# Replacing per-instruction waits on matmuls in the edge loop with one drain and one hand-made semaphore per step

A Trainium2 kernel in Tile, reviewed for correctness before it was run.

## The reference

~~~python
import numpy as np
import jax
import jax.numpy as jnp
def _softmax(x, axis=-1):
    return jax.nn.softmax(x, axis=axis)
def _gelu(x):
    return jax.nn.gelu(x, approximate=True)
def _silu(x):
    return jax.nn.silu(x)
def _sigmoid(x):
    return jax.nn.sigmoid(x)
def _layernorm(x, axis=-1, eps=1e-05):
    m = jnp.mean(x, axis=axis, keepdims=True)
    v = jnp.var(x, axis=axis, keepdims=True)
    return (x - m) / jnp.sqrt(v + eps)
def _scatter_add(tgt, idx, src, axis=0):
    return tgt.at[idx].add(src)
def _segment_sum(src, seg, n):
    return jax.ops.segment_sum(src, seg, n)
kernel_name = 'mk_gnn_resnorm_d1_gnn_r8_98109c'
def setup_inputs(seed: int=0):
    np.random.seed(seed)
    _w = jnp.asarray
    def _rec_inputs():
        import jax
        import jax.numpy as jnp
        _gk = jax.random.key(seed)
        x = -8.776e-05 + 1 * jax.random.normal(jax.random.fold_in(_gk, 1), (12500, 128), jnp.float32)
        src = jax.random.randint(jax.random.fold_in(_gk, 2), (400000,), 0, 12500, jnp.int32)
        dst = jnp.minimum((12500 * jax.random.uniform(jax.random.fold_in(_gk, 3), (400000,)) ** 2.0).astype(jnp.int32), 99999)
        _o = jnp.argsort(dst, stable=True)
        src = src[_o]
        dst = dst[_o]
        edge_weight = jax.random.uniform(jax.random.fold_in(_gk, 12), (400000,), jnp.float32, 0.0, 12)
        return (x, src, dst, edge_weight)
    x, src, dst, edge_weight = _rec_inputs()
    def _L0_gnn_setup():
        import jax, jax.numpy as jnp
        import numpy as np
        import math
        N_ATOMS = 5000
        HIDDEN = 128
        NUM_RBF = 50
        CUTOFF = 10.0
        N_EDGES = 80000
        key = jax.random.key(seed)
        ks = jax.random.split(key, 12)
        s = lambda fan_in: 1.0 / np.sqrt(fan_in)
        inp = {'h': jax.random.normal(ks[0], (N_ATOMS, HIDDEN), dtype=jnp.float32), 'edge_index': jax.random.randint(ks[1], (2, N_EDGES), 0, N_ATOMS, dtype=jnp.int64), 'distances': jax.random.uniform(ks[2], (N_EDGES,), dtype=jnp.float32) * 12.0, 'fw1': jax.random.uniform(ks[3], (NUM_RBF, HIDDEN), jnp.float32, -s(NUM_RBF), s(NUM_RBF)), 'fb1': jnp.zeros((HIDDEN,), jnp.float32), 'fw2': jax.random.uniform(ks[4], (HIDDEN, HIDDEN), jnp.float32, -s(HIDDEN), s(HIDDEN)), 'fb2': jnp.zeros((HIDDEN,), jnp.float32), 'pw': jax.random.uniform(ks[5], (HIDDEN, HIDDEN), jnp.float32, -s(HIDDEN), s(HIDDEN)), 'pb': jnp.zeros((HIDDEN,), jnp.float32), 'mw1': jax.random.uniform(ks[6], (HIDDEN, HIDDEN), jnp.float32, -s(HIDDEN), s(HIDDEN)), 'mb1': jnp.zeros((HIDDEN,), jnp.float32), 'mw2': jax.random.uniform(ks[7], (HIDDEN, HIDDEN), jnp.float32, -s(HIDDEN), s(HIDDEN)), 'mb2': jnp.zeros((HIDDEN,), jnp.float32)}
        return inp
    _L0_gnn_all = _L0_gnn_setup()
    _L0_gnn_in = {k: v for k, v in _L0_gnn_all.items() if k in ('fw1', 'fb1', 'fw2', 'fb2', 'pw', 'pb', 'mw1', 'mb1', 'mw2', 'mb2')}
    del _L0_gnn_all
    return {'x': x, 'src': src, 'dst': dst, 'edge_weight': edge_weight, 'L0_gnn_fw1': _L0_gnn_in['fw1'], 'L0_gnn_fb1': _L0_gnn_in['fb1'], 'L0_gnn_fw2': _L0_gnn_in['fw2'], 'L0_gnn_fb2': _L0_gnn_in['fb2'], 'L0_gnn_pw': _L0_gnn_in['pw'], 'L0_gnn_pb': _L0_gnn_in['pb'], 'L0_gnn_mw1': _L0_gnn_in['mw1'], 'L0_gnn_mb1': _L0_gnn_in['mb1'], 'L0_gnn_mw2': _L0_gnn_in['mw2'], 'L0_gnn_mb2': _L0_gnn_in['mb2']}
def reference(x, src, dst, edge_weight, L0_gnn_fw1, L0_gnn_fb1, L0_gnn_fw2, L0_gnn_fb2, L0_gnn_pw, L0_gnn_pb, L0_gnn_mw1, L0_gnn_mb1, L0_gnn_mw2, L0_gnn_mb2):
    import jax
    import jax.numpy as jnp
    def _L0_gnn_ref(h, edge_index, distances, fw1, fb1, fw2, fb2, pw, pb, mw1, mb1, mw2, mb2):
        import jax, jax.numpy as jnp
        import numpy as np
        import math
        N_ATOMS = 5000
        HIDDEN = 128
        NUM_RBF = 50
        CUTOFF = 10.0
        N_EDGES = 80000
        src, dst = (edge_index[0], edge_index[1])
        num_atoms = h.shape[0]
        width = CUTOFF / NUM_RBF * 0.5
        centers = jnp.linspace(0.0, CUTOFF, NUM_RBF)
        rbf = jnp.exp(-(distances[:, None] - centers) ** 2 / (2.0 * width * width))
        cut = 0.5 * (jnp.cos(jnp.pi * distances / CUTOFF) + 1.0) * (distances <= CUTOFF).astype(h.dtype)
        W = (jax.nn.silu(rbf @ fw1 + fb1) @ fw2 + fb2) * cut[:, None]
        messages = (h[src] @ pw + pb) * W
        agg = jax.ops.segment_sum(messages, dst, num_segments=num_atoms)
        return h + (jax.nn.silu(agg @ mw1 + mb1) @ mw2 + mb2)
    edge_index = jnp.stack([src, dst])
    x = _layernorm(x + _L0_gnn_ref(x, edge_index, edge_weight, L0_gnn_fw1, L0_gnn_fb1, L0_gnn_fw2, L0_gnn_fb2, L0_gnn_pw, L0_gnn_pb, L0_gnn_mw1, L0_gnn_mb1, L0_gnn_mw2, L0_gnn_mb2), axis=-1)
    return x
_drawn_inputs = setup_inputs
def setup_inputs(seed=0):
    import zlib
    import numpy as np
    out = dict(_drawn_inputs(seed))
    spreads = {'L0_gnn_fb1': (0.0, 0.8),
     'L0_gnn_fb2': (0.0, 0.346),
     'L0_gnn_pb': (0.0, 0.432),
     'L0_gnn_mb1': (0.0, 0.512),
     'L0_gnn_mb2': (0.0, 0.1)}
    factors = {'edge_weight': 4.688, 'L0_gnn_fw1': 8.0, 'L0_gnn_fw2': 7.36, 'L0_gnn_pw': 3.245}
    for name, (base, spread) in spreads.items():
        noise = np.random.default_rng([zlib.crc32(name.encode()), seed]).standard_normal(out[name].shape)
        drawn = base * np.exp(spread * noise) if base else spread * noise
        out[name] = jnp.asarray(drawn.astype(out[name].dtype))
    for name, factor in factors.items():
        out[name] = (out[name] * factor).astype(out[name].dtype)
    return out
~~~

## The kernel before

This version passed the check below.

Parts that the change does not touch are left out, as marked.

~~~python
import math
from contextlib import ExitStack
import concourse.bass as bass
import concourse.tile as tile
from concourse import mybir
from concourse.bass import ds
from concourse.masks import make_identity
from concourse._compat import with_exitstack
from concourse.expressions import smin
F32 = mybir.dt.float32
BF16 = mybir.dt.bfloat16
I32 = mybir.dt.int32
U8 = mybir.dt.uint8
AF = mybir.ActivationFunctionType
OP = mybir.AluOpType
AX = mybir.AxisListType
PSUM = bass.MemoryType.PSUM
DRAM = bass.MemoryType.DRAM
P = 128
CUTOFF = 10.0
NUM_RBF = 50
KR = NUM_RBF + 1
LN_EPS = 1e-5
W = 128
WIDE_0 = 128
WIDTHS = (56, 56, 80, 112, 80, 104, 128)
QT = 4
QE = QT * P
WS = 500
SB = 14
RB = 8
ROWS = (309, 256, 512, 512, 512, 512, 512)
CAPS = (84, 72, 136, 136, 136, 136, 136)
QB = (0, 13, 24, 46, 69, 91, 114, 141)
NC_ = len(QB) - 1
WIDE_C = 4
NQ = QB[-1]
NL = 139
AHEAD = 3
AHEAD_X = 7
FROM_X = 12
EARLY_X = 3
REST_AT = 1
FIRST_AT = 2
MORE_US = 1.5
GOT = 13
X_BUFS = 8
MASK_0 = 4
LATER = 63, (0, 1, 2, 3, 8, 9, 10, 11, 12)
OTHERS = 4, 5, 6, 7
OWN_4 = 66
DIRECT = 32
FIRST = 16
LISTS = 5
PACE = ((2, 17), (3, 26), (4, 36), (5, 54), (7, 95), (9, 125), (10, 144), (12, 170), (18, 250), (24, 324), (30, 373), (36, 458), (42, 544), (48, 612), (54, 691), (60, 754), (66, 826), (72, 902), (78, 982), (84, 1071), (90, 1139), (96, 1218), (102, 1306), (108, 1357), (114, 1414), (120, 1461), (126, 1518), (132, 1580), (138, 1646), (139, 1666))
VECTORS = ("TensorScalarPtr", "TensorTensor", "CopyPredicated", "TensorReduce", "TensorCopy",
           "BNStats")
SPILL = 4
OWN_0 = dict(length=0, two=1, part=2, f_src=3, f_dl=3, mark=5, f_cut=4, inside=1)
CLEARED = 3000
CLEAR_Q = 28
CLEAR_C = 2
PACK_US = 1.5
EARLY_US = 7
BY_SP = BY_ACT = SINGLY = ()
WERE = 22, 36, 45, 62, 67, 68, 86, 100, 102, 113, 124, 134, 135
A_ROW = 0.58
A_ROW_LATE = 0.42
AT_ONCE = 32
ACT_AT_ONCE = 16
HIDE = (3, 2, 4)
FROM_BANK = 3
LATE_0 = 4.0
DONE = (0.162, 4.9, 2.0, 1.3)
LAST = {264: 11264, 268: 11520, 270: 11776, 274: 12032, 276: 12288}
TAIL = {80: 4, 84: 4, 88: 2, 90: 2, 92: 2, 94: 2, 96: 2}
LOAD_AT = {80: 12, 84: 11, 88: 10, 90: 9}
NODES = 70
@with_exitstack
def kernel_body(
# ... lines 81 to 88 left out
    fw2: bass.AP,
    fb2: bass.AP,
    pw: bass.AP,
    pb: bass.AP,
# ... lines 93 to 97 left out
):
    nc = tc.nc
    N, H = x.shape
    E = src.shape[0]
    R_MAX = max(ROWS)
    NT = -(-N // P)
    NP = 2 * NQ
    MW = 2 * (NQ * QE + QE)
    CLEAR = (0, 128 * P, 384 * P, MW)
# ... lines 107 to 111 left out
    keep = ctx.enter_context(tc.tile_pool(name="keep", bufs=1))
    dram = ctx.enter_context(tc.tile_pool(name="dram", bufs=1, space=DRAM))
    work = ctx.enter_context(tc.tile_pool(name="work", bufs=2))
    ps = ctx.enter_context(tc.tile_pool(name="ps", bufs=2, space=PSUM))
    x_sb, loaded = {}, [0]
    to_store = []
    def store():
        while to_store:
            t0, y, eng = to_store.pop(0)
            node_dma(t0, y, out, True, eng=eng)
    def load_x(t0, n=None):
        store()
        t = x4_sb[loaded[0] % X_BUFS]
        loaded[0] += 1
        assert t0 in x_sb or all(y is not t for y in x_sb.values())
        node_dma(t0, t, x, False, n)
        x_sb[t0] = t
    def rows(t0, n=None):
        n = n or TAIL.get(t0, 4)
        return [min(P, N - t * P) for t in range(t0, min(t0 + n, NT))]
    def alike(r):
# ... lines 133 to 136 left out
    def in_turn(v, n):
        return v.rearrange("f (t p) -> f t p", p=P) if n % P == 0 else v
    def node_dma(t0, sb, dr, store, n=None, eng=nc.sync, at=None):
        for a, m, k in alike(rows(t0, n)):
            d = dr[ds((t0 + a) * P if at is None or a else at, m * k)].rearrange("(p t) f -> p t f", p=k)
            s = sb[:k, a:a + m]
            eng.dma_start(d, s) if store else eng.dma_start(s, d)
    raw = {}
    def load_rows(c):
        raw[c] = []
        of = (("r_src", src, I32), ("r_d", edge_weight, I32), ("r_dst", dst, I32))
        for name, ap, dt in of if c == 0 else of[1:] + of[:1]:
            t = work.tile([P, R_MAX], dt, name=name, bufs=2)[:, :ROWS[c]]
# ... lines 150 to 155 left out
    ident = keep.tile([P, P], F32, name="ident")
    make_identity(nc, ident)
    quad_sb = [keep.tile([P, QT, H], F32, name=f"quad{k}") for k in range(GOT)]
    x4_sb = [keep.tile([P, QT, H], F32, name=f"x4{k}") for k in range(X_BUFS)]
# ... lines 160 to 162 left out
    part_i = keep.tile([P, 1], I32, name="part_i")
    nc.gpsimd.iota(part_i, pattern=[[0, 1]], base=0, channel_multiplier=1)
    zero_i = keep.tile([P, 376], I32, name="zero_i")
    packed = dram.tile([LISTS, MW], I32, name="packed")
    def clear_packed(k, eng):
        a, b = CLEAR[k:k + 2]
        for i in range(LISTS if k == 0 else 3):
            v = packed[i, a:b].rearrange("(p w) -> p w", p=P)
            for w0 in range(0, (b - a) // P, 376):
                n = min(376, (b - a) // P - w0)
                eng.dma_start(v[:, w0:w0 + n], zero_i[:, :n])
    aggT = keep.tile([P, N], F32, name="aggT")
    to_clear = [(n0, min(n0 + WS, N)) for n0 in range(0, N, WS)]
    def clear(pieces=1, to=N):
        while pieces and to_clear and to_clear[0][0] < to:
            a, b = to_clear.pop(0)
            nc.scalar.activation(aggT[:, a:b], iota_n[:, :b - a], AF.Copy, scale=0.0)
            pieces -= 1
    def row(ap):
        return ap.rearrange("(o f) -> o f", o=1)
    def load(name, shape, ap, eng=nc.sync):
        t = keep.tile(shape, F32, name=name)
        eng.dma_start(t, ap)
        return t
    def load_bias(name, ap, eng=nc.sync):
        return load(name + "_f", [96, H], row(ap).to_broadcast([96, H]), eng)
    load_rows(0)
# ... lines 190 to 193 left out
    w1_sb = keep.tile([P, 2, H], F32, name="w1_sb")
    fb2_f, mb1_f, mb2_f = (keep.tile([96, H], F32, name=k) for k in ("fb2_f", "mb1_f", "mb2_f"))
    fw2_sb, mw1_sb, mw2_sb = (keep.tile([H, H], F32, name=k)
# ... lines 197 to 202 left out
    eps = keep.tile([P, 1], F32, name="eps")
    part_f = keep.tile([P, 1], F32, name="part_f")
    nc.vector.memset(eps, LN_EPS)
    half_pi = keep.tile([P, 1], F32, name="half_pi")
    nc.vector.memset(half_pi, math.pi / 2)
    warm = keep.tile([P, 1], F32, name="warm")
    nc.scalar.copy(warm, half_pi)
    ones = keep.tile([P, P], F32, name="ones")
    nc.vector.memset(ones, 1.0)
    ones_b = keep.tile([96, QE], BF16, name="ones_b")
    nc.vector.memset(ones_b, 1.0)
    bias_b = {}
    for name in ("pb", "fb2", "mb1", "mb2"):
        bias_b[name] = keep.tile([96, 4, H], BF16, name=name + "_b")
    for name in ("pb", "fb2", "mb1", "mb2"):
        nc.vector.memset(bias_b[name], 0.0)
    took = keep.tile([P, NC_ + 1], F32, name="took")
    nc.vector.memset(took, 0.0)
    low = keep.tile([P, NC_ + 1], F32, name="low")
    nc.vector.memset(low, 0.0)
    nc.vector.tensor_copy(part_f, part_i)
    iota_n = keep.tile([P, WS], F32, name="iota_n")
# ... lines 225 to 229 left out
    even = keep.tile([64, 64], F32, name="even")
    before = keep.tile([P, P], F32, name="before")
    nc.vector.tensor_scalar(before, iota_n[:, :P], part_f, None, op0=OP.is_gt)
    FIRST_W = 2 * DIRECT * P
    turns, end = (keep.tile([P, 1], F32, name=k) for k in ("turns", "end"))
    side_of = {}
    def sides(n, v=nc.gpsimd):
        side = side_of[n] = keep.tile([P, 1], F32, name=f"side{n}")
# ... lines 238 to 246 left out
    k_f, rbf_scale, rbf_bias = (keep.tile([P, 1], F32, name=k)
# ... lines 248 to 255 left out
    def part_of(name, t, k, less=True):
        p = work.tile([96, H], BF16, name=f"part{k}", bufs=1)
# ... lines 258 to 262 left out
        return lambda: nc.vector.tensor_sub(t, t, p)
    def rows_times(to, lT, w, bias_b, r):
        for a, c, m in alike(r):
            nc.tensor.matmul(to[:m, a:a + c, :], ones_b[:, :m], bias_b[:, :c, :], start=True,
# ... lines 267 to 270 left out
    srci = keep.tile([P, NP, 2], I32, name="srci")
    cut = keep.tile([P, NP, 2], F32, name="cut")
    dl = keep.tile([P, NP, 2], F32, name="dl")
    base_i = keep.tile([1, NP], I32, name="base_i")
    cnt = keep.tile([P, NC_], F32, name="cnt")
    span = keep.tile([P, NC_], F32, name="span")
    run = keep.tile([P, 1], F32, name="run")
    bad_i = keep.tile([1, 3], I32, name="bad_i")
    late_f = keep.tile([P, NC_], F32, name="late_f")
    nc.vector.memset(late_f, 0.0)
    lim = keep.tile([64, NC_], F32, name="lim")
    def shift_of(c):
        return DONE[1 if c < 2 else 2 if c < WIDE_C else 3]
    def limits(v):
# ... lines 285 to 287 left out
        root = keep.tile([64, NC_], F32, name="root")
# ... lines 289 to 297 left out
    proj = nc.dram_tensor("proj", [N, H], F32).ap()
    near_d = nc.dram_tensor("near_d", [NP, 2 * P], F32).ap()
    free = [ps.tile([P, 512], F32, name=f"bank{k}", bufs=1) for k in range(4)]
    held = []
    def bank(own=None):
        while not free:
            go_on(next(c for c in held if c != own))
        return free.pop(0)
    def twice_silu(ph, s, t):
        nc.scalar.activation(t, ph, AF.Tanh, scale=0.5)
        nc.vector.scalar_tensor_tensor(s, t, 1.0, ph, op0=OP.add, op1=OP.mult)
# ... lines 309 to 316 left out
    LB = RB + SB
# ... lines 318 to 368 left out
    def columns(c, nodes, r_d, first, D, CAP, at_i):
        n = CAP - D
        front = nodes[:, D:CAP]
        def rowed(dt, name):
            return work.tile([P, max(CAPS)], dt, name=name, bufs=1)[:, :CAP]
# ... lines 374 to 390 left out
        line = work.tile([P, max(CAPS), 2], I32, name="line", bufs=2)[:, :n]
# ... lines 392 to 407 left out
    def place_at(at, side):
        at_f = work.tile([P, 1], F32, name="at_f")
        nc.vector.tensor_scalar(at_f, at[:, 0:1], 2.0, end, op0=OP.mult, op1=OP.min)
        at_i = work.tile([P, 1], I32, name="at_i")
# ... lines 412 to 424 left out
    def pack_first():
        c, R, CAP, D = 0, ROWS[0], CAPS[0], DIRECT
        bits = (R - 1).bit_length()
        def rowed(dt, name, bufs=1):
            return work.tile([P, R_MAX], dt, name=name, bufs=bufs)[:, :R]
        def few(dt, name):
            return work.tile([P, D], dt, name=name, bufs=1)
        r_d, r_dst, r_src = raw[c]
        key = work.tile([P, R_MAX], F32, name="key", tag="step", bufs=1)[:, :R]
# ... lines 434 to 437 left out
        for k in range(0, FIRST, 8):
            most_f = work.tile([P, 8], F32, name="most_f")
# ... lines 440 to 463 left out
        first = work.tile([P, 1], F32, name="first")
# ... lines 465 to 471 left out
        def listing():
            t = ps.tile([P, 2, 2 * W], F32, name="sums", bufs=2)
# ... lines 474 to 506 left out
        rest = work.tile([P, 1], F32, name="rest", bufs=1)
# ... lines 508 to 540 left out
        turned_d = work.tile([D, P], F32, name="turned_d", bufs=1)
# ... lines 542 to 557 left out
    def direct_rest(length, dl_d, few, p_d):
        D = DIRECT
# ... lines 560 to 575 left out
    def pack(c):
        R, CAP = ROWS[c], CAPS[c]
        bits = (R - 1).bit_length()
        def rowed(dt, name, n=R, bufs=1):
            return work.tile([P, max(n, R_MAX) if n == R else max(CAPS)], dt, name=name,
                             bufs=bufs)[:, :n]
        r_d, r_dst, r_src = raw[c]
        first = work.tile([P, 1], F32, name="first")
# ... lines 584 to 642 left out
        for b in range(bits):
# ... lines 644 to 656 left out
            if early:
                go = ps.tile([P, 2, 2 * W], F32, name="sums", bufs=2)
# ... lines 659 to 684 left out
    def unpack(c):
# ... lines 686 to 690 left out
        pair = work.tile([64, 3, 512], I32, name="pair", bufs=1)
# ... lines 692 to 697 left out
        if c < 2:
            more_ = np_ if c == 0 else SPILL
            also = work.tile([P, 2, QE], F32, name="s", bufs=3).bitcast(I32)
# ... lines 701 to 712 left out
        def paired(dt, name):
# ... lines 714 to 720 left out
            return work.tile([64, 256], dt, name=name, bufs=1)[:np_]
# ... lines 722 to 727 left out
        if c == NC_ - 1:
            spread = paired(F32, "f_cut")
            nc.vector.scalar_tensor_tensor(spread, two, float(1 << 2 * SB), iota_n[:np_, :256],
                                           op0=OP.is_lt, op1=OP.mult)
            nc.vector.tensor_add(f_src, part, spread)
# ... lines 733 to 743 left out
        def later(more=0.0):
            if c or known[0] >= DIRECT // QT:
                awake[c] = clock[0] + (5.0 if known[0] >= QB[c + 1] else 1.0 if c == 0 else 2.5) + more
                return 0.0
# ... lines 748 to 756 left out
        def to_places(f, to):
# ... lines 758 to 760 left out
            if to is srci:
                lengths()
                yield 1.4 if c < 2 else 0.8
            if to is dl:
                nc.tensor.matmul(tp[0:1, 0, P:P + np_], base, ident[:np_, :np_], start=True, stop=True)
            yield later(-2.0 if c == 1 and to is srci else 0.0)
            nc.vector.tensor_copy(to[:, p0:p0 + np_, :].rearrange("p r j -> p j r"),
                                  tp[:, :, :np_])
            if to is dl:
                nc.vector.tensor_copy(base_i[:, p0:p0 + np_], tp[0:1, 0, P:P + np_])
            back(t)
# ... lines 772 to 779 left out
        if mine:
            at_row = work.tile([64, P], I32, name="at_row", bufs=3)
# ... lines 782 to 787 left out
        base = work.tile([64, 1], F32, name="base", bufs=4)[:np_]
# ... lines 789 to 791 left out
        if c < WIDE_C:
            t, tp = turned()
            nc.tensor.matmul(tp[:np_, 0, 0:1], even[:np_, :np_], base, start=True, stop=True)
            yield later()
            base = work.tile([64, 1], F32, name="base", bufs=4)[:np_]
# ... lines 797 to 800 left out
        nc.vector.tensor_scalar(f_dl, part, base, None, op0=OP.subtract)
        yield from to_places(f_dl, dl)
        yield 2.4
        mark = paired(F32, "mark")
# ... lines 805 to 826 left out
    def turn(t0, x4=None):
# ... lines 828 to 834 left out
        xT = work.tile([P, 4 * P], F32, name="xT", bufs=3)
# ... lines 836 to 838 left out
    def project(t0):
        r = rows(t0, 4)
        b = bank()
        h = b.rearrange("p (k f) -> p k f", k=4)
        rows_times(h, xT_of.pop(t0), pw_sb, bias_b["pb"], r)
        hp = work.tile([P, 4, H], F32, name="hp", bufs=3)
        for a, c, m in alike(r):
            nc.scalar.copy(hp[:m, a:a + c], h[:m, a:a + c])
        free.append(b)
        node_dma(t0, hp, proj, True, 4)
    def multiply(q):
        b = bank()
        h = b.rearrange("p (k f) -> p k f", k=4)
        rows_times(h, xT_of.pop(("got", q)), pw_sb, bias_b["pb"], [P] * 4)
        nc.scalar.copy(got_of[q], h)
        free.append(b)
    d_of, rbf_of, ph_of, t_of, s_of, pu_of, got_of, pa_of, hot_of = ({} for _ in range(9))
    row_sb = nc.alloc_sbuf_tensor("row_sb", [P, 5, H], F32).ap()
    def own(q, name, also):
        k = q % (4 if q >= OWN_4 else 2)
        if k > 1:
            return quad_sb[OTHERS[2 * also + k - 2]]
        if (name, k) not in own_sb:
            own_sb[name, k] = keep.tile([P, QT, H], F32, name=f"{name}{k}")
# ... lines 863 to 865 left out
    ROW_SEMS = 3
    row_sem = [[tc.alloc_semaphore(f"rows{k}_{i}") for i in range(ROW_SEMS)] for k in range(2)]
    d_sb = nc.alloc_sbuf_tensor("d_sb", [P, 3, QE], F32).ap()
    d_sem = [tc.alloc_semaphore(f"lengths{i}") for i in range(3)]
    last_own = {}
    def on_own(dma, sem, group):
        dma.then_inc(sem, 16)
        tc.no_tile_sem_insts.add(dma.ins.name)
        own = group, str(dma.ins.engine)
        if any(group == g for g, _ in last_own):
            tc.declare_no_dep(dma.ins, group=group, keep=last_own.get(own, []),
                              reason="who read the buffer waited on sem")
        last_own[own] = [dma.ins]
        tc.add_to_no_dep_group(group, dma.ins)
    def one_row(act):
        eng, of, n = (nc.scalar, BY_ACT, ACT_AT_ONCE) if act else (nc.sync, BY_SP, AT_ONCE)
        q, e, i = singles[act].pop(0)
        k = of.index(q)
        if e == 0:
            alone[q] = row_sb[:, 3 + k % 2, :] if act else row_sb[:, k % 3, :]
        if e % n == 0:
            _, regs[act] = nc.values_load_multi_w_load_instructions(
                i[:, e:e + n], engines=[eng.engine], min_val=0,
                max_val=(N - 1) * 4 * H, skip_runtime_bounds_check_because=
                "sources are at most N - 1 where they are copied")
        row = eng.dma_start(alone[q][e:e + 1, :].bitcast(U8),
                            proj.rearrange("n f -> (n f)").bitcast(U8)[ds(regs[act][e % n], 4 * H)]
                            .rearrange("(o f) -> o f", o=1))
# ... lines 894 to 903 left out
    def fetch(q, idx=None, table=None, js=range(QT)):
        got = quad_sb[place_of(q) if q >= 0 else 0]
        for j in js:
# ... lines 907 to 912 left out
            if PACE[0][0] <= q < NL:
                tc.add_manual_dep(
                    g.ins, vectors[min(pace(q, j), len(vectors)) - 1],
                    mybir.DependencyInfo(mybir.DependencyClass.Sync, mybir.DependencyReason.DATA))
        got_of[q] = got
    def quads(o):
        return [q for q in (2 * o, 2 * o + 1) if q < NL]
    def radial(o, lengths):
        n = math.prod(lengths.shape) // QE
# ... lines 922 to 925 left out
        else:
            d = d_sb[:, o % 3, :]
            eng = nc.sync if o < 3 else nc.scalar
            on_own(eng.dma_start(d, v.to_broadcast([64, 2, QE])), d_sem[o % 3], "lengths")
        d_of[o] = d, n
    next_o, based = [0], [0]
    def radials(to):
        while next_o[0] < min(to, based[0] + 3, -(-NL // 2)):
            o = next_o[0]
            if not all(chunk_of(q) in stored for q in quads(o)):
# ... lines 936 to 941 left out
    def basis(o):
# ... lines 943 to 946 left out
            radials(o + 1)
        d, n = d_of.pop(o)
        u = 2 * KR
        rbf = work.tile([P, QE], F32, name="rbf")
        if o >= 0:
            nc.scalar.wait_ge(d_sem[o % 3], 16 * (o // 3 + 1))
        a = nc.scalar.activation(rbf[:u], d[:u], AF.Square, bias=rbf_bias[:u], scale=rbf_scale[:u])
        if o >= 0:
            tc.declare_no_dep(a.ins, group="lengths", reason="waits on d_sem")
        beside(HIDE[0])
        nc.scalar.activation(rbf[:u], rbf[:u], AF.Exp, scale=-1.0 / (2.0 * width * width))
        beside(HIDE[1])
        rbf_of[o] = rbf, n
        if o >= 0:
            based[0] = o + 1
            radials(o + 4)
    def first(o):
        rbf, n = rbf_of.pop(o)
        ph = ps.tile([P, 2, QE], F32, name="ph", bufs=1)
        for h in range(n):
            nc.tensor.matmul(ph[:, h, :], w1_sb[:2 * KR, h, :], rbf[:2 * KR], start=True, stop=True)
        ph_of[o] = ph, n
    def silu(o):
        ph, n = ph_of.pop(o)
        s = work.tile([P, 2, QE], F32, name="s", bufs=3)
        nc.scalar.activation(s[:, :n], ph[:, :n], AF.Silu)
        beside(HIDE[2])
        for h in range(n):
            s_of[2 * o + h] = s[:, h]
    def second(q):
        s = s_of.pop(q)
        pu = bank()
        nc.tensor.matmul(pu, ones_b[:, :P], bias_b["fb2"].rearrange("k j f -> k (j f)"), start=True,
                         stop=False)
        for j in range(QT):
            nc.tensor.matmul(pu[:, j * H:(j + 1) * H], s[:, j * P:(j + 1) * P], fw2_sb,
                             start=False, stop=(j == QT - 1))
        pu_of[q] = pu
    def message(q, js=(0, QT)):
        gathers(q + 1)
        msg = own(q, "msg", 0)
        a, b = js
        if q in SINGLY and a == 0:
            act = q in BY_ACT
            k = (BY_ACT if act else BY_SP).index(q)
            assert q in alone and all(s[0] != q for s in singles[act])
            nc.vector.wait_ge(row_sem[act][k % ROW_SEMS], 16 * P * (k // ROW_SEMS + 1))
            m = nc.vector.tensor_mul(msg[:, 0, :], pu_of[q][:, :H], alone.pop(q))
            tc.declare_no_dep(m.ins, group="rows", reason="waits on row_sem")
            a = 1
        nc.vector.tensor_mul(msg[:, a:b, :], pu_of[q].rearrange("p (j f) -> p j f", j=QT)[:, a:b, :],
                             got_of[q][:, a:b, :])
        if b == QT:
            free.append(pu_of.pop(q))
            got_of.pop(q)
        gathers()
        return msg
    def place(q):
        hot = own(q, "hot", 1)
        for j in range(QT):
            at = 2 * q + j // 2, slice(j % 2, j % 2 + 1)
            nc.vector.tensor_scalar(hot[:, j, :wide(q)], iota_n[:, :wide(q)], dl[:, at[0], at[1]],
                                    cut[:, at[0], at[1]], op0=OP.is_equal, op1=OP.mult)
            gathers()
        hot_of[q] = hot
    def wide(q):
        return WIDE_0 if q < DIRECT // QT else WIDTHS[chunk_of(q)]
    def windows(q):
        return 1 if chunk_of(q) < WIDE_C else 2
    def sum_up(q, msg, js=range(QT)):
        hot = hot_of[q]
        if q % 2 == 0 and 0 in js:
            pa_of["two"] = ps.tile([P, 2, 2 * W], F32, name="sums", bufs=2)
        pa = pa_of[q] = pa_of["two"][:, q % 2, :]
        n = QT // windows(q)
        for j in js:
            k = j // n
            nc.tensor.matmul(pa[:, k * W:k * W + wide(q)], msg[:, j, :], hot[:, j, :wide(q)],
                             start=(j % n == 0), stop=(j % n == n - 1))
    bases = {}
    def bases_of(quads_now):
        a, n = quads_now[0], 2 * len(quads_now)
        step = 2 // windows(a)
        _, v = nc.values_load_multi_w_load_instructions(
            base_i[0:1, 2 * a:2 * a + n].rearrange("o (w t) -> o w t", t=step)[:, :, 0],
            engines=[mybir.EngineType.DVE], min_val=0, max_val=N - wide(quads_now[-1]),
            skip_runtime_bounds_check_because="bases are destinations, and end in the table")
        for i, (q, k) in enumerate((q, k) for q in quads_now for k in range(windows(q))):
            bases[q, k] = v[i]
    def base_of(q, ks=(0, 1)):
        for k in ks:
            if k == windows(q):
                break
            _, v = nc.values_load_multi_w_load_instructions(
                base_i[0:1, 2 * q + k:2 * q + k + 1], engines=[mybir.EngineType.DVE],
                min_val=0, max_val=N - wide(q),
                skip_runtime_bounds_check_because="bases are destinations, and end in the table")
            bases[q, k] = v[0]
    def added(q):
        return max((q - 2) // 2 * 2 if q < NL - 14 else q - 1 if q < NL - 8 else q, 0)
    def add(q, ks=(0, 1)):
        pa = pa_of[q]
        for k in ks[:windows(q)]:
            to = aggT[:, ds(bases.pop((q, k)), wide(q))]
            nc.vector.tensor_add(to, to, pa[:, k * W:k * W + wide(q)])
            gathers()
        done[0] = q + (ks[-1] == 1)
    zs_of, py_of, done = {}, {}, [0]
    def node_first(t0, sums=None):
        n = sum(rows(t0))
        if sums is None:
            assert done[0] == NL or t0 * P + n <= done_to(2 * done[0])
            sums = aggT[:, t0 * P:t0 * P + n]
        pz = bank()
        nc.tensor.matmul(pz[:, :n], bias_b["mb1"][:, 0, :], ones_b[:, :n], start=True, stop=False)
        nc.tensor.matmul(pz[:, :n], mw1_sb, sums, start=False, stop=True)
        s = work.tile([P, QE], F32, name="zs", tag="hp", bufs=3)
        nc.scalar.activation(in_turn(s[:, :n], n), by_tile(pz[:, :n], n), AF.Silu)
        free.append(pz)
        zs_of[t0] = s
    def node_second(t0):
        py_of[t0] = bank()
        rows_times(py_of[t0].rearrange("p (k f) -> p k f", k=4), zs_of.pop(t0),
                   mw2_sb, bias_b["mb2"], rows(t0))
    def node_x(t0):
        py_of[t0] = bank()
        py, y = py_of[t0].rearrange("p (k f) -> p k f", k=4), x_sb[t0]
        n = len(rows(t0))
        nc.tensor.matmul(py[:, :n, :], ones_b[:, :P], bias_b["mb2"][:, :n, :], start=True, stop=False)
        for k, m in enumerate(rows(t0)):
            for _ in range(2):
                nc.tensor.matmul(py[:m, k, :], ident[:m, :m], y[:m, k, :], start=False, stop=False)
    def node_rest(t0, st):
        py = py_of[t0].rearrange("p (k f) -> p k f", k=4)
        z = zs_of.pop(t0)
        for k, m in reversed(list(enumerate(rows(t0)))):
            nc.tensor.matmul(py[:m, k, :], z[:, k * P:k * P + m], mw2_sb, start=False, stop=(k == 0))
        for k, m in enumerate(rows(t0)):
            nc.vector.bn_stats(st[:m, k, :], py[:m, k, :])
# ... lines 1086 to 1095 left out
    def variances(group, st):
        n = sum(len(rows(t)) for t in group)
        both = work.tile([P, 20, 2], F32, name="both_m", bufs=2)[:, :n]
        dif, v = (work.tile([P, 20], F32, name=k, bufs=2)[:, :n] for k in ("dif", "v"))
# ... lines 1100 to 1102 left out
        nc.vector.tensor_add(v, both[:, :, 1], dif)
        return group, both, v
    def roots(group, both, v):
        s = work.tile([P, 20], F32, name="dev", bufs=2)[:, :v.shape[1]]
        nc.scalar.activation(s, v, AF.Sqrt, bias=eps, scale=1.0 / H)
        return group, both, s
    def deviations(group, st):
        return roots(*variances(group, st))
    def scales(group, both, s):
        n = s.shape[1]
        r, by = (work.tile([P, 20], F32, name=k, bufs=2)[:, :n] for k in ("rs", "by"))
        nc.vector.reciprocal(r, s)
        nc.vector.scalar_tensor_tensor(by, both[:, :, 0], -0.5, r, op0=OP.mult, op1=OP.mult)
        at = 0
        for t in group:
            ready.append((t, r[:, at:], by[:, at:]))
            at += len(rows(t))
    def normalize(t0, rs, by, on=(), eng=nc.sync):
        y = x_sb.pop(t0)
        for k in range(len(rows(t0))):
            scaled(t0, y, rs, by, k, k in on)
        to_store.append((t0, y, eng))
    def scaled(t0, y, rs, by, k, on_vector):
        m = rows(t0)[k]
# ... lines 1127 to 1133 left out
    def statistics():
        st = work.tile([P, 20, 6], F32, name="st")
        nc.vector.memset(st, 0.0)
        return st
    def finish(t0, at):
        n = sum(rows(t0))
        y = x_sb[t0] = x4_sb[0]
        node_dma(t0, y, x, False, eng=nc.gpsimd, at=at)
        sums = quad_sb[OTHERS[0]].rearrange("p j f -> p (j f)")[:, :n]
        nc.vector.tensor_copy(sums, aggT[:, ds(at, n)])
# ... lines 1144 to 1149 left out
        for k in range(len(rows(t0))):
            scaled(t0, y, rs, by, k, False)
        node_dma(t0, x_sb.pop(t0), out, True, eng=nc.gpsimd, at=at)
    def finish_all():
        with tc.For_i(0, N // (4 * P), 1) as block:
# ... lines 1155 to 1160 left out
    for t0 in range(0, min(TAIL), 4):
        while (done_to(2 * added(at_q)) < min((t0 + 4) * P, N) or at_q % 4 == 0) and at_q < NL:
            at_q += 1
        begin[t0] = [at_q, at_q + 1, at_q + (4 if NODES + 24 < at_q < NL - 20 else 3)]
        at_q += 2 if at_q % 4 == 1 else 3
    early = list(begin)
    begin[early[-1]][2] -= 1
    assert begin[early[-1]][2] <= NL - 3
    def nodes(q):
        store()
        while deep:
            scales(*deep.pop(0))
        for _ in ready[:1 if q < NL - 6 else 2]:
            normalize(*ready.pop(0))
        for k, t0 in enumerate(early):
# ... lines 1176 to 1198 left out
    def keep_busy(n):
        ph = ps.tile([P, 2, QE], F32, name="ph", bufs=1)
        for k in range(n):
            nc.tensor.matmul(ph[:, k % 2, :], ones_b[:, :P],
                             bias_b["mb2"].rearrange("k j f -> k (j f)"), start=True, stop=True)
    def count():
        miss = keep.tile([P, 5], F32, name="miss")
# ... lines 1206 to 1215 left out
        cp = bank()
        nc.tensor.matmul(cp[:1, :5], ones[:, 0:1], miss[:, :5], start=True, stop=True)
        nc.vector.tensor_reduce(miss[0:1, 0:1], cp[:1, :3], AX.X, OP.add)
        nc.vector.tensor_scalar(miss[0:1, 1:2], cp[:1, 4:5], float(-NL * QE), 0.0,
                                op0=OP.add, op1=OP.max)
        nc.vector.tensor_add(miss[0:1, 1:2], miss[0:1, 1:2], cp[:1, 3:4])
# ... lines 1222 to 1235 left out
    def pack_until(us, among=2):
        while clock[0] < us and todo and todo[0] < among:
            have = [c for c in todo[:3] if c < among and (c == 0 or c - 1 in sent or c == todo[0])]
            have.sort(key=lambda c: 0 if c in sent and known[0] < QB[c + 1] else 1)
            c = next((c for c in have if awake[c] <= clock[0]), None)
# ... lines 1241 to 1244 left out
    def multiplies(to):
        while times[0] < min(FROM_X, to):
            assert fetched[0] >= QT * min(times[0] + 2, FROM_X)
            if times[0] + 1 < FROM_X:
                turn(("got", times[0] + 1), got_of[times[0] + 1])
            multiply(times[0])
            times[0] += 1
# ... lines 1252 to 1261 left out
    for k, t0 in enumerate(tiles):
# ... lines 1263 to 1272 left out
        if k in (16, 19, 22):
            if k > 16:
                take_off()
                clock[0] += 0.3
            take_off = part_of("fb2", fb2_f, (k - 16) // 3, False)
        if k == 16:
            load_rows(2)
# ... lines 1280 to 1291 left out
    tensor += 1.0
    turn(("got", 0), got_of[0])
    for k in range(EARLY_X):
        multiplies(k + 1)
# ... lines 1296 to 1301 left out
        if k == FIRST_AT:
            first(0)
            silu(0)
        fetches(tensor, FROM_X)
    while known[0] < QB[2]:
# ... lines 1307 to 1309 left out
    for o in (0, 1) if FIRST_AT >= EARLY_X else (1,):
        first(o)
        silu(o)
        pack_until(clock[0] + MORE_US, 3)
    for q in (0, 1):
# ... lines 1315 to 1318 left out
    place(0)
    clock[0] += 1.3
    def octs(q):
        return q // 4 * 2 + 2 + q % 4
    some, counted = None, []
    for q in range(NL - 7):
        while todo and q + 2 >= DIRECT // QT and todo[0] <= chunk_of(min(q + 2, NQ - 1)):
            go_on(todo[0])
        msg = message(q)
        nodes(q)
        most[0] = room(q)
        fetches(clock[0], most[0])
        fetches(math.inf, min(NL, q + AHEAD + 1))
        gathers()
        assert fetched[0] > QT * min(NL - 1, q + AHEAD)
        if q >= CLEAR_Q:
            clear()
# ... lines 1336 to 1338 left out
        one_by_one()
        multiplies(q + 1 + EARLY_X)
        if q + 2 < NL:
            second(q + 2)
        if q % 4 < 2 and 2 * octs(q) < NL:
            first(octs(q))
            silu(octs(q))
        if q % 4 == 3:
            for o in (q // 4 * 2 + 4, q // 4 * 2 + 5):
                if 2 * o < NL and q < NL - 8:
                    basis(o)
        sum_up(q, msg)
        now = range(added(q), added(q + 1))
        at_once = len(now) == 2 and wide(now[0]) == wide(now[1]) and windows(now[0]) == windows(now[1])
        if at_once:
            bases_of(list(now))
        else:
            for k in now:
                base_of(k, (0,))
# ... lines 1358 to 1371 left out
            part_of(*(("mb1", mb1_f) if q < NODES - 5 else ("mb2", mb2_f)), (q - NODES + 8) % 3)
        if not todo and not counted:
            counted.append(q)
            count()
        elif counted and some is None and fetched[0] >= QT * NL and not queue:
            some = nc.values_load(bad_i[0:1, 2:3], min_val=0, max_val=3 * E)
    def house(q):
        nonlocal some
        most[0] = room(q)
        fetches(clock[0], most[0])
        fetches(math.inf, min(NL, q + AHEAD + 1))
        gathers(q + AHEAD + 1)
        one_by_one()
        clock[0] = max(clock[0], there_at[q]) + 2.5
        summed[q] = clock[0] - 1.8
        if some is None and counted and fetched[0] >= QT * NL:
            some = nc.values_load(bad_i[0:1, 2:3], min_val=0, max_val=3 * E)
    def silu_next():
        nc.scalar.activation(warm, half_pi, AF.Silu)
    def normal(n):
        for _ in range(n):
            normalize(*ready.pop(0))
            store()
    assert not todo and counted and not ready[1:] and not deep and done[0] == NL - 7
    last_st = last_st[0]
    q = NL - 7
    house(q)
    msg = message(q)
    second(q + 2)
    sum_up(q, msg)
    node_second(84)
    node_stats(80, last_st[:, 4:])
    bases_of(list(range(q, NL)))
    place(q + 1)
    for o in (octs(q), octs(q + 1)):
        basis(o)
    add(q)
    normal(1)
    q += 1
    house(q)
    msg = message(q)
    second(q + 2)
    first(octs(q - 1))
    silu(octs(q - 1))
    sum_up(q, msg)
    place(q + 1)
    node_stats(84, last_st[:, 8:])
# ... lines 1419 to 1422 left out
    house(q)
    msg = message(q)
    second(q + 2)
    first(octs(q - 1))
    silu(octs(q - 1))
    sum_up(q, msg)
    node_second(88)
    place(q + 1)
# ... lines 1431 to 1435 left out
    house(q)
    msg = message(q)
    second(q + 2)
    node_second(90)
    sum_up(q, msg)
    place(q + 1)
    node_stats(90, last_st[:, 14:])
# ... lines 1443 to 1447 left out
    house(q)
    msg = message(q)
    second(q + 2)
    node_x(96)
    sum_up(q, msg)
    place(q + 1)
    st = statistics()
# ... lines 1455 to 1458 left out
    place(q + 2)
    p, q = NL - 2, NL - 1
    house(p)
    msg = message(p)
    node_second(92)
    keep_busy(3)
    sum_up(p, msg)
    node_stats(92, st)
    sum_up(q, message(q, (0, 1)), (0,))
# ... lines 1468 to 1473 left out
    sum_up(q, message(q, (2, 3)), (2,))
    normalize(*ready.pop(0), on=(0, 1))
    store()
    normal(1)
# ... lines 1478 to 1489 left out
    mean, r = (work.tile([P, 20], F32, name=k, bufs=2)[:, :2] for k in ("by", "rs"))
# ... lines 1491 to 1497 left out
    free.append(py)
    normalize(*ready.pop(0), eng=nc.scalar)
    store()
    node_dma(96, y, out, True)
    normalize(*ready.pop(0), on=(0, 1), eng=nc.scalar)
    store()
    nc.remove_inst_callback(logged)
    def more(q):
# ... lines 1506 to 1514 left out
        pa_of["two"] = ps.tile([P, 2, 2 * W], F32, name="sums", bufs=2)
# ... lines 1516 to 1518 left out
    def everything():
        nc.vector.memset(aggT, 0.0)
        steps, seen = -(-E // QE), -E % QE // P
        left = work.tile([P, 1], F32, name="left", bufs=1)
        nc.vector.memset(left, float(steps - 1))
        def again(e0):
            def column(ap, dt, name):
                t = work.tile([P, QT], dt, name=name, bufs=1)
# ... lines 1527 to 1531 left out
            loc = work.tile([P, QT], F32, name="loc", bufs=1)
            nc.vector.tensor_copy(loc, loc_i)
            wgt = work.tile([P, QT], F32, name="wgt", bufs=1)
            near = work.tile([P, QT], F32, name="near", bufs=1)
            nc.vector.tensor_scalar(near, lengths, CUTOFF, 0.5, op0=OP.is_le, op1=OP.mult)
            if seen:
                last = work.tile([P, 1], F32, name="last", bufs=1)
# ... lines 1539 to 1541 left out
            fold(wgt, lengths, work.tile([P, QT], F32, name="fold_f", bufs=1),
                 work.tile([P, QT], I32, name="fold_i", bufs=1))
# ... lines 1544 to 1581 left out
_INS = ["x", "src", "dst", "edge_weight", "L0_gnn_fw1", "L0_gnn_fb1", "L0_gnn_fw2", "L0_gnn_fb2",
        "L0_gnn_pw", "L0_gnn_pb", "L0_gnn_mw1", "L0_gnn_mb1", "L0_gnn_mw2", "L0_gnn_mb2"]
def kernel(**inputs):
# ... lines 1585 to 1591 left out
    for name in _INS:
        a = _np.ascontiguousarray(inputs[name])
        arrays[f"in_{name}_dram"] = a
        args.append(nc.dram_tensor(f"in_{name}_dram", a.shape, _mybir.dt.from_np(a.dtype), kind="ExternalInput").ap())
    shape = tuple(_np.shape(inputs["x"]))
    args.append(nc.dram_tensor("out_0_dram", shape, _mybir.dt.float32, kind="ExternalOutput").ap())
# ... lines 1598 to 1602 left out
~~~

## The change

The main loop over quads relied on automatically generated waits between the PE and the Vector and Scalar engines for every product. This version ends each step from `FROM_DRAIN` on with a PE drain that increments `pe_sem`. The Vector and Scalar engines wait for the step they need, and their instructions are then declared free of dependencies on the group "products". `silu` moves behind the drain of its step so that the same count also covers `first`.

~~~diff
--- before.py
+++ after.py
@@ -49,8 +49,9 @@
 LATER = 63, (0, 1, 2, 3, 8, 9, 10, 11, 12)
 OTHERS = 4, 5, 6, 7
 OWN_4 = 66
 DIRECT = 32
+FROM_DRAIN = 4
 FIRST = 16
 LISTS = 5
 PACE = ((2, 17), (3, 26), (4, 36), (5, 54), (7, 95), (9, 125), (10, 144), (12, 170), (18, 250), (24, 324), (30, 373), (36, 458), (42, 544), (48, 612), (54, 691), (60, 754), (66, 826), (72, 902), (78, 982), (84, 1071), (90, 1139), (96, 1218), (102, 1306), (108, 1357), (114, 1414), (120, 1461), (126, 1518), (132, 1580), (138, 1646), (139, 1666))
 VECTORS = ("TensorScalarPtr", "TensorTensor", "CopyPredicated", "TensorReduce", "TensorCopy",
@@ -851,8 +852,28 @@
         h = b.rearrange("p (k f) -> p k f", k=4)
         rows_times(h, xT_of.pop(("got", q)), pw_sb, bias_b["pb"], [P] * 4)
         nc.scalar.copy(got_of[q], h)
         free.append(b)
+    pe_sem = tc.alloc_semaphore("products")
+    step_q, waited = [-1], {}
+    def drained():
+        d = nc.tensor.drain()
+        d.then_inc(pe_sem, 1)
+        tc.no_tile_sem_insts.add(d.ins.name)
+    def product(i):
+        if step_q[0] >= FROM_DRAIN:
+            tc.add_to_no_dep_group("products", i.ins)
+    def behind(eng, q):
+        n = q - FROM_DRAIN + 1
+        if step_q[0] < 0 or n <= 0:
+            return False
+        if n > waited.get(str(eng.engine), 0):
+            waited[str(eng.engine)] = n
+            eng.wait_ge(pe_sem, n)
+        return True
+    def no_word(i, on=True):
+        if on:
+            tc.declare_no_dep(i.ins, group="products", reason="the engine waited on pe_sem")
     d_of, rbf_of, ph_of, t_of, s_of, pu_of, got_of, pa_of, hot_of = ({} for _ in range(9))
     row_sb = nc.alloc_sbuf_tensor("row_sb", [P, 5, H], F32).ap()
     def own(q, name, also):
         k = q % (4 if q >= OWN_4 else 2)
@@ -949,11 +970,13 @@
         u = 2 * KR
         rbf = work.tile([P, QE], F32, name="rbf")
         if o >= 0:
             nc.scalar.wait_ge(d_sem[o % 3], 16 * (o // 3 + 1))
+        known_q = behind(nc.scalar, step_q[0] - 2)
         a = nc.scalar.activation(rbf[:u], d[:u], AF.Square, bias=rbf_bias[:u], scale=rbf_scale[:u])
         if o >= 0:
             tc.declare_no_dep(a.ins, group="lengths", reason="waits on d_sem")
+        no_word(a, known_q)
         beside(HIDE[0])
         nc.scalar.activation(rbf[:u], rbf[:u], AF.Exp, scale=-1.0 / (2.0 * width * width))
         beside(HIDE[1])
         rbf_of[o] = rbf, n
@@ -963,51 +986,59 @@
     def first(o):
         rbf, n = rbf_of.pop(o)
         ph = ps.tile([P, 2, QE], F32, name="ph", bufs=1)
         for h in range(n):
-            nc.tensor.matmul(ph[:, h, :], w1_sb[:2 * KR, h, :], rbf[:2 * KR], start=True, stop=True)
+            product(nc.tensor.matmul(ph[:, h, :], w1_sb[:2 * KR, h, :], rbf[:2 * KR], start=True,
+                                     stop=True))
         ph_of[o] = ph, n
     def silu(o):
         ph, n = ph_of.pop(o)
         s = work.tile([P, 2, QE], F32, name="s", bufs=3)
-        nc.scalar.activation(s[:, :n], ph[:, :n], AF.Silu)
+        known_q = behind(nc.scalar, step_q[0])
+        no_word(nc.scalar.activation(s[:, :n], ph[:, :n], AF.Silu), known_q)
         beside(HIDE[2])
         for h in range(n):
             s_of[2 * o + h] = s[:, h]
     def second(q):
         s = s_of.pop(q)
         pu = bank()
-        nc.tensor.matmul(pu, ones_b[:, :P], bias_b["fb2"].rearrange("k j f -> k (j f)"), start=True,
-                         stop=False)
+        product(nc.tensor.matmul(pu, ones_b[:, :P], bias_b["fb2"].rearrange("k j f -> k (j f)"),
+                                 start=True, stop=False))
         for j in range(QT):
-            nc.tensor.matmul(pu[:, j * H:(j + 1) * H], s[:, j * P:(j + 1) * P], fw2_sb,
-                             start=False, stop=(j == QT - 1))
+            product(nc.tensor.matmul(pu[:, j * H:(j + 1) * H], s[:, j * P:(j + 1) * P], fw2_sb,
+                                     start=False, stop=(j == QT - 1)))
         pu_of[q] = pu
     def message(q, js=(0, QT)):
         gathers(q + 1)
         msg = own(q, "msg", 0)
         a, b = js
+        known_q = behind(nc.vector, q - 2)
         if q in SINGLY and a == 0:
             act = q in BY_ACT
             k = (BY_ACT if act else BY_SP).index(q)
             assert q in alone and all(s[0] != q for s in singles[act])
             nc.vector.wait_ge(row_sem[act][k % ROW_SEMS], 16 * P * (k // ROW_SEMS + 1))
             m = nc.vector.tensor_mul(msg[:, 0, :], pu_of[q][:, :H], alone.pop(q))
             tc.declare_no_dep(m.ins, group="rows", reason="waits on row_sem")
+            no_word(m, known_q)
             a = 1
-        nc.vector.tensor_mul(msg[:, a:b, :], pu_of[q].rearrange("p (j f) -> p j f", j=QT)[:, a:b, :],
-                             got_of[q][:, a:b, :])
+        m = nc.vector.tensor_mul(msg[:, a:b, :],
+                                 pu_of[q].rearrange("p (j f) -> p j f", j=QT)[:, a:b, :],
+                                 got_of[q][:, a:b, :])
+        no_word(m, known_q)
         if b == QT:
             free.append(pu_of.pop(q))
             got_of.pop(q)
         gathers()
         return msg
     def place(q):
         hot = own(q, "hot", 1)
+        known_q = behind(nc.vector, q - (4 if q >= OWN_4 + 4 else 2))
         for j in range(QT):
             at = 2 * q + j // 2, slice(j % 2, j % 2 + 1)
-            nc.vector.tensor_scalar(hot[:, j, :wide(q)], iota_n[:, :wide(q)], dl[:, at[0], at[1]],
+            i = nc.vector.tensor_scalar(hot[:, j, :wide(q)], iota_n[:, :wide(q)], dl[:, at[0], at[1]],
                                     cut[:, at[0], at[1]], op0=OP.is_equal, op1=OP.mult)
+            no_word(i, known_q)
             gathers()
         hot_of[q] = hot
     def wide(q):
         return WIDE_0 if q < DIRECT // QT else WIDTHS[chunk_of(q)]
@@ -1020,10 +1051,11 @@
         pa = pa_of[q] = pa_of["two"][:, q % 2, :]
         n = QT // windows(q)
         for j in js:
             k = j // n
-            nc.tensor.matmul(pa[:, k * W:k * W + wide(q)], msg[:, j, :], hot[:, j, :wide(q)],
-                             start=(j % n == 0), stop=(j % n == n - 1))
+            product(nc.tensor.matmul(pa[:, k * W:k * W + wide(q)], msg[:, j, :],
+                                     hot[:, j, :wide(q)], start=(j % n == 0),
+                                     stop=(j % n == n - 1)))
     bases = {}
     def bases_of(quads_now):
         a, n = quads_now[0], 2 * len(quads_now)
         step = 2 // windows(a)
@@ -1047,9 +1079,10 @@
     def add(q, ks=(0, 1)):
         pa = pa_of[q]
         for k in ks[:windows(q)]:
             to = aggT[:, ds(bases.pop((q, k)), wide(q))]
-            nc.vector.tensor_add(to, to, pa[:, k * W:k * W + wide(q)])
+            known_q = behind(nc.vector, q)
+            no_word(nc.vector.tensor_add(to, to, pa[:, k * W:k * W + wide(q)]), known_q)
             gathers()
         done[0] = q + (ks[-1] == 1)
     zs_of, py_of, done = {}, {}, [0]
     def node_first(t0, sums=None):
@@ -1321,8 +1354,9 @@
     def octs(q):
         return q // 4 * 2 + 2 + q % 4
     some, counted = None, []
     for q in range(NL - 7):
+        step_q[0] = q
         while todo and q + 2 >= DIRECT // QT and todo[0] <= chunk_of(min(q + 2, NQ - 1)):
             go_on(todo[0])
         msg = message(q)
         nodes(q)
@@ -1341,14 +1375,17 @@
         if q + 2 < NL:
             second(q + 2)
         if q % 4 < 2 and 2 * octs(q) < NL:
             first(octs(q))
-            silu(octs(q))
         if q % 4 == 3:
             for o in (q // 4 * 2 + 4, q // 4 * 2 + 5):
                 if 2 * o < NL and q < NL - 8:
                     basis(o)
         sum_up(q, msg)
+        if q >= FROM_DRAIN:
+            drained()
+        if q % 4 < 2 and 2 * octs(q) < NL:
+            silu(octs(q))
         now = range(added(q), added(q + 1))
         at_once = len(now) == 2 and wide(now[0]) == wide(now[1]) and windows(now[0]) == windows(now[1])
         if at_once:
             bases_of(list(now))
@@ -1374,8 +1411,9 @@
             counted.append(q)
             count()
         elif counted and some is None and fetched[0] >= QT * NL and not queue:
             some = nc.values_load(bad_i[0:1, 2:3], min_val=0, max_val=3 * E)
+    step_q[0] = -1
     def house(q):
         nonlocal some
         most[0] = room(q)
         fetches(clock[0], most[0])
~~~

## The check

The check is the build for the chip, then a run in the instruction-level simulator with its race detector on. The run must end, and the outputs must be finite and agree with the reference within bounds. The ways it can end:

A. it passes
B. a data race: two accesses to the same memory (SBUF, PSUM or DRAM) that nothing orders, a PSUM bank conflict among them
C. a semaphore race: a wait that different increments can meet, or an increment or clear that is not ordered with a wait and can change what the wait sees
D. deadlock or hang: instructions wait on each other for ever, whether the build finds the cycle, the simulator stops, or the run times out
E. NaN or inf turns up in an output or on the way
F. wrong values: finite, but they differ from the reference by more than the check allows
G. a read of memory that was never written or still holds another tile's data, or an access out of bounds
H. the build refuses the kernel: no space, an operand or instruction that the hardware rules do not allow, or a check of the builder such as low-precision accumulation
I. the chip stops the program with an error

## The review, before the run

**Counts.** `drained()` runs once per step for q = 4..131, so after step q `pe_sem` holds q − 3. `behind` waits for `q - FROM_DRAIN + 1`, the same number. The drain is the only incrementer and the last value is 128. Matmuls of steps 0..3 are outside the group, and there n ≤ 0 returns False, so ordinary dependencies stay. `step_q[0] = -1` restores them in the tail.

**Deadlock.** Every wait names a drain already emitted: `message` q−2, `place` q−2 or q−4, `basis` q−2, `silu` q (now after `drained()`), `add` at most q. With in-order engines no cycle appears. The existing `d_sem` waits already rely on that order.

**Dropped dependencies, one by one**
- `message(q)` reads `pu_of[q]`, written by `second(q)` in step q−2 before that drain. It overwrites `msg`, last read by `sum_up(q-2)` up to 65 and by `sum_up(q-4)` from 68 on. Covered.
- `place(q)`: with two buffers the last reader is q−2. From 70 on there are four and the wait is q−4. At 68 and 69 the earlier users are 64 and 65, with waits 66 and 67. Covered.
- `basis` at q = 4m+3 makes o = 2m+4 and 2m+5. The two `rbf` slots were read by `first(2m+2)` and `first(2m+3)` in steps 4m and 4m+1. The wait for q−2 = 4m+1 covers both.
- `silu`: `ph` is written in the same step before the drain. With three `s` slots, the previous readers ran in `second` calls of earlier steps. Covered.
- Write-after-read by PE stays automatic: matmuls only join the group and declare nothing themselves.
- `aggT` against `node_first` stays tracked, because those matmuls do not pass through `product`.

**The place deserving least trust: `add`.** It waits with `behind(nc.vector, q)` for the quad it reads. The PSUM tile, however, is shared by two quads: `pa_of["two"] = ps.tile([P, 2, 2 * W], F32, name="sums", bufs=2)`. Its size is 2 × 256 × 4 = 2048 bytes per partition, exactly one bank. The even quad uses the first half and the odd quad the second.

For q < 125, `added` makes odd step q add q−3 and q−2. That is a complete pair, and the wait for q−2 covers both writers.

From `NL - 14` = 125 the schedule changes to `q - 1`:
- Step 125: `range(124, 125)`, so `add(124)`. It is emitted after `sum_up(125)`, which writes the other half of the same bank.
- `add(124)` waits only for drain 124, n = 121. The earlier Vector waits, `message(125)` and `place` of 125 or 126, name still older drains.
- Steps 127 and 129 repeat this: `add(126)` beside `sum_up(127)`, and `add(128)` beside `sum_up(129)`.
- Steps 126, 130 and 131 are safe. Their adds read the other tile, or wait for the bank's last writer so far.

Before the change, automatic bank-level tracking made `add(124)` wait for the matmuls of `sum_up(125)`. Those matmuls are now members of "products", and `no_word` removes exactly that edge. No visible wait replaces it.

The timing also brings them together. `sum_up(125)` starts when `message(125)` ends, and the Vector engine then proceeds to its short placement work and the add. The columns are disjoint, so a byte-level view looks clean. The Trainium skill's page "PSUM — Partial Sum Buffer" says that different columns of one bank and quadrant still collide, and that a colliding read can return wrong data. The wait should have been for the last emitted writer of the bank, here the odd partner.

**Smaller doubts.** `basis` declares one instruction free of two groups, "lengths" and "products". If the second call replaced the first, the build could object. The drain has no operands and must keep its place behind the matmuls. Shapes, dtypes, start and stop flags and numerics are unchanged.

A 17%, B 66%, C 3%, D 5%, E 1%, F 2%, G 1%, H 4%, I 1%

Forecast: B

## The result

The version failed with a data race.

~~~text
PsumBankConflict: PSUM bank conflict (core 0): DVE READ(sums_6963) and the earlier PE WRITE(sums_6963) both use PSUM bank 4, partitions 0-31, and nothing orders them: the earlier instruction is PE instruction #1973 and engine DVE is only synchronized with PE instructions through #1963. Two engines may not access one 2048-byte PSUM bank within the same 32-partition quadrant at the same time, reads included and whether or not their bytes overlap (here partitions 0-127 on PE and 0-127 on DVE): the bank is one single-ported RAM per partition and the hardware does not arbitrate. On trn2 the NEFF runs to completion and NRT reports TRAINIUM_NC_ERROR_TYPE_PSUM_COLLISION (NRT_EXEC_COMPLETED_WITH_ERR, code 1004), a colliding read can return corrupted data and a colliding Activation or DVE write is mostly dropped; measured for every pairing of a PE write, an Activation read or write and a DVE read or write in one block, clean across quadrants and across banks. Order the two with a semaphore wait, or put them on different banks. (neuron-cc's scheduler fences such pairs, in a pass concourse does not run; Tile serializes the accesses to each PSUM bank.)
Prior Instruction I-7008 :  PE Matmult out=[dt.float32@sums_6963_set+384:[[512, 128], [1, 128]]] in=[dt.float32@quad7_80_set+384:[[512, 128], [1, 128]], dt.float32@quad5_78_set+384:[[512, 128], [1, 128]]] start_tensor_calc=False stop_tensor_calc=True tile_size=(128, 128) tile_position=(0, 0) 
Current Instruction I-7099 : DVE TensorTensor out=[dt.float32@aggT_99_set:R[DVE_tmp_10215][[12500, 128], [1, 128]]] in=[dt.float32@aggT_99_set:R[DVE_tmp_10215][[12500, 128], [1, 128]], dt.float32@sums_6963_set:[[512, 128], [1, 128]]] op=AluOpType.add  update:S[DVE_49]+=2
~~~

## The repair

A later version passed the same check. Against the failing version:

~~~diff
--- before.py
+++ after.py
@@ -971,19 +971,20 @@
         rbf = work.tile([P, QE], F32, name="rbf")
         if o >= 0:
             nc.scalar.wait_ge(d_sem[o % 3], 16 * (o // 3 + 1))
         known_q = behind(nc.scalar, step_q[0] - 2)
         a = nc.scalar.activation(rbf[:u], d[:u], AF.Square, bias=rbf_bias[:u], scale=rbf_scale[:u])
         if o >= 0:
             tc.declare_no_dep(a.ins, group="lengths", reason="waits on d_sem")
         no_word(a, known_q)
         beside(HIDE[0])
-        nc.scalar.activation(rbf[:u], rbf[:u], AF.Exp, scale=-1.0 / (2.0 * width * width))
+        no_word(nc.scalar.activation(rbf[:u], rbf[:u], AF.Exp, scale=-1.0 / (2.0 * width * width)),
+                known_q)
         beside(HIDE[1])
         rbf_of[o] = rbf, n
         if o >= 0:
             based[0] = o + 1
             radials(o + 4)
     def first(o):
         rbf, n = rbf_of.pop(o)
         ph = ps.tile([P, 2, QE], F32, name="ph", bufs=1)
         for h in range(n):
@@ -1074,19 +1075,19 @@
                 min_val=0, max_val=N - wide(q),
                 skip_runtime_bounds_check_because="bases are destinations, and end in the table")
             bases[q, k] = v[0]
     def added(q):
         return max((q - 2) // 2 * 2 if q < NL - 14 else q - 1 if q < NL - 8 else q, 0)
     def add(q, ks=(0, 1)):
         pa = pa_of[q]
         for k in ks[:windows(q)]:
             to = aggT[:, ds(bases.pop((q, k)), wide(q))]
-            known_q = behind(nc.vector, q)
+            known_q = behind(nc.vector, min(q | 1, step_q[0]))
             no_word(nc.vector.tensor_add(to, to, pa[:, k * W:k * W + wide(q)]), known_q)
             gathers()
         done[0] = q + (ks[-1] == 1)
     zs_of, py_of, done = {}, {}, [0]
     def node_first(t0, sums=None):
         n = sum(rows(t0))
         if sums is None:
             assert done[0] == NL or t0 * P + n <= done_to(2 * done[0])
             sums = aggT[:, t0 * P:t0 * P + n]
~~~

## Which parts matter

Each of these was run through the same check:

- only the part of the repair at lines 980 to 980 (from `nc.scalar.activation(rbf[:u], rbf[:u], AF.Exp, scale=-1.0 / (2.0 * wid`) of the failing version: failed with a data race, as before
- only the part of the repair at lines 1083 to 1083 (from `known_q = behind(nc.vector, q)`) of the failing version: passed the check

## Why

**The shared bank.** `sum_up` allocates one tile for two quads: `ps.tile([P, 2, 2 * W], F32, name="sums", bufs=2)`. It is 2 × 256 × 4 = 2048 bytes per partition, so it is one bank. The even quad writes columns 0–255 and the odd quad columns 256–511. The bank is free of PE writes only when the odd partner has finished.

**The missing wait.** `add` waited with `behind(nc.vector, q)`, which names the drain of the quad being read. For an even q that drain comes before the odd partner's matmuls. Those matmuls had joined "products" through `product`, and `no_word` told Tile to add no dependency from the add to any of them. The bank ordering that Tile would have supplied was dropped, and no hand-made wait took its place.

**Which pair was reported.** The matmul writes `sums_6963_set+384` with `stop_tensor_calc=True`. The offset is 256 + 128, so it is the odd quad, second window, j = 3. Its operands are `quad7` and `quad5`. In `own`, those are the hot and msg buffers only for `q % 4` = 3 and q ≥ 66. A width of 128 puts q in the last chunk, from 114 on. The DVE instruction reads offset 0, which is the even partner's first window.

**Which step.**
- `added(q)` makes odd steps from 7 to 123 add q−3 and q−2. The first of these, `add(q-3)`, names only drain q−3. It is saved by `message(q)`, where the Vector engine has already waited for drain q−2.
- At step 124, `added(124)` = 122 and `added(125)` = 124, so quads 122 and 123 are added one step sooner. `message(124)` waited only for drain 122, and `add(122)` asks for drain 122 again. `sum_up(123)` may still be writing the bank.
- In steps 125 to 129 each add follows one step behind. `add(124)`, `add(126)` and `add(128)` run in steps 125, 127 and 129, each behind its partner's `sum_up`.

Of the quads that these operands allow, the waits and the code order above leave 123 or 127 as the writer. Step 124 comes first in code order. The message does not state the step, so this last choice is an inference.

**The repair.** The cure is `behind(nc.vector, min(q | 1, step_q[0]))`. `q | 1` is the odd partner, so `add(122)` waits for drain 123 and `add(126)` for drain 127. This is a real semaphore wait, not a silenced check. That line alone passed.

The clamp matters at step 130, where `add(130)` runs before `sum_up(131)` is emitted. In Vector order the unclamped wait for drain 131 would stand before `message(131)`. On PE, `sum_up(131)` needs that message and stands before drain 131. Each would then wait for the other (not run). With the clamp, the later PE write is ordered after the add by Tile, because matmuls declare nothing themselves.

The `no_word` around the Exp activation has nothing to do with the fault. Alone it still failed with a data race. It drops one more automatic dependency, on an instruction that follows Square and its `pe_sem` wait on the same engine.

**Not settled.** The run stopped at one conflict, so no run shows that the other pairs also collide.

## On a chip

Yes, it could do harm if the two accesses overlap in time. The Trainium skill's page "PSUM — Partial Sum Buffer" states that a PE write and a VectorE read of the same bank and quadrant raise an error even on disjoint columns, and that colliding reads mostly get wrong data, which `add` would put into `aggT`. Whether they would overlap on a given run is not shown.

## The review in hindsight

The forecast was right. The deciding step was setting the size of the "sums" tile against the wait in `add`: one bank, two quads, and a wait naming only the quad being read.

The list of unsafe steps was incomplete. The review wrote "For q < 125, `added` makes odd step q add q−3 and q−2" and took every earlier step as closed. It did not evaluate step 124, where `added(125)` already uses the new branch. There 122 and 123 are added with the Vector engine only past drain 122, so `add(122)` races with `sum_up(123)`. Substituting q = 124 into `range(added(q), added(q + 1))` shows it.

The lead example, `add(124)` beside `sum_up(125)`, is also not the reported pair. For 125, `q % 4` is 1, so its buffers are not `quad5` and `quad7`. The race in that pair follows from the code but was not the one shown.

"the wait for q−2 covers both writers" was right in its result, but did not say which wait. `add(q-3)` is issued before `add(q-2)`, and what covers it is the wait in `message(q)`.

## What to carry to other kernels

When hand-made semaphores replace automatic dependencies on PSUM, wait at least for the last emitted writer of the bank, not just for the writer of the columns being read, and check that later writers of the bank still wait for the read. Check how many logical buffers share each 2 KiB bank. Where a schedule changes partway, evaluate the trip before the change too, because `range(f(q), f(q + 1))` already uses the new rule there. A wait moved later must not name an increment that itself needs work standing behind the wait.
